# A change to a kernel

A Trainium2 kernel in raw Bass. Each change is traced through the code before it is run; then its result is given, and at the end why.

## The inputs

From the reference program:

~~~python
kernel_name = 'mk_gnn_preln_d2_gnn_r8_378f46'
~~~

The reference program's inputs, by name, type and shape:

~~~text
x: float32 [6250, 128]
src: int32 [200000]
dst: int32 [200000]
edge_attr_128: float32 [200000, 128]
L0_gnn_msg_W1: float32 [384, 128]
L0_gnn_msg_b1: float32 [128]
L0_gnn_msg_W2: float32 [128, 128]
L0_gnn_msg_b2: float32 [128]
L0_gnn_upd_W1: float32 [256, 128]
L0_gnn_upd_b1: float32 [128]
L0_gnn_upd_W2: float32 [128, 128]
L0_gnn_upd_b2: float32 [128]
L0_gnn_ln_gamma: float32 [128]
L0_gnn_ln_beta: float32 [128]
L1_gnn_W_l: float32 [128, 128]
L1_gnn_b_l: float32 [128]
L1_gnn_W_r: float32 [128, 128]
L1_gnn_b_r: float32 [128]
L1_gnn_att: float32 [4, 32]
L1_gnn_bias: float32 [128]
~~~

## The kernel

This version passes the check below. Parts that the changes do not touch are left out, as marked.

~~~python
from contextlib import ExitStack
import concourse.bass as bass
from concourse import mybir
F32 = mybir.dt.float32
BF16 = mybir.dt.bfloat16
I32 = mybir.dt.int32
I16 = mybir.dt.int16
ALU = mybir.AluOpType
ACT = mybir.ActivationFunctionType
P = 128
J = 4
EG = P * J
W = 32
H = 4
U = 8
NTB = 7
HALF = NTB * P // 2
BIG = 1.0e30
# ... lines 19 to 23 left out
SLOPE = 0.2
# ... lines 25 to 29 left out
def hold(eng, sem, count):
    if isinstance(count, int) and count <= 0:
        return
    eng.wait_ge(sem, count)
    if not isinstance(count, int):
        eng.sem_inc(GATES[str(eng.engine)], 1)
# ... lines 36 to 41 left out
        rnd = rnd - 1
# ... lines 43 to 47 left out
    for rnd in range(min(peel, full)):
# ... lines 49 to 55 left out
        last = full if rest else full - 1
# ... lines 57 to 68 left out
def gnn_program(nc, t):
    N = t["x"].shape[0]
    E = t["src"].shape[0]
# ... lines 72 to 76 left out
    NR = -(-E // (EG * U))
    G = NR * U
    NBLK = -(-G // P)
    while G % NBLK:
        NBLK += 1
    GB = G // NBLK
    LAST = N - (N // P) * P
# ... lines 84 to 86 left out
    k.NR, k.G, k.NBLK, k.GB, k.LAST = NR, G, NBLK, GB, LAST
    k.groups = -(-E // EG)
    k.tiles = -(-N // P)
# ... lines 90 to 93 left out
    with ExitStack() as ctx:
# ... lines 95 to 103 left out
        k.tab_l = dram("tab_l", [NP, P], F32)
        k.tab_r = dram("tab_r", [NP, P], F32)
        k.tab_r3 = dram("tab_r3", [NP, 3, P], BF16)
        k.tab_es = dram("tab_es", [H, NP], F32)
        k.dst_rows = dram("dst_rows", [G, EG], I16)
        k.X = sb("X", [P, NT, P], F32)
        k.HT = sb("HT", [P, NP + LEAD * P], F32)
        k.acc = sb("acc", [P, 2, NP], F32)
# ... lines 112 to 120 left out
        k.ident = sb("ident", [P, P], F32)
        k.ones = sb("ones", [P, P], F32)
# ... lines 123 to 135 left out
        k.eps = sb("eps", [P, 1], F32)
# ... lines 137 to 139 left out
        k.u1 = sb("u1", [P, 2, P], F32)
        k.u2 = sb("u2", [P, P], F32)
        k.wl = sb("wl", [P, P], F32)
        k.wr = sb("wr", [P, P], F32)
        k.wlr = sb("wlr", [P, 2, P], F32)
        k.w2u = sb("w2u", [P, P], F32)
        k.b2u = sb("b2u", [P, 1], F32)
        k.wsum = sb("wsum", [P, P], F32)
        k.ub2_bc = sb("ub2_bc", [P, P], F32)
# ... lines 149 to 151 left out
        k.gamma_bc = sb("gamma_bc", [P, P], F32)
        k.beta_bc = sb("beta_bc", [P, P], F32)
        k.blr_bc = sb("blr_bc", [P, 2, P], F32)
        k.ub1 = sb("ub1", [P, 1], F32)
        k.bl = sb("bl", [P, 1], F32)
        k.br = sb("br", [P, 1], F32)
        k.blr = sb("blr", [P, 1], F32)
        k.bias = sb("bias", [P, 1], F32)
# ... lines 160 to 162 left out
        k.att_wn = sb("att_wn", [P, P], F32)
        k.bank = [ctx.enter_context(nc.psum_tensor(f"bank{i}", [P, 512], F32)) for i in range(8)]
# ... lines 165 to 192 left out
def prelude(nc, t, k, ctx, sems, ring, xn, at, r1, spare, stats):
    E, G, GB, NBLK, NT = k.E, k.G, k.GB, k.NBLK, k.NT
# ... lines 195 to 226 left out
    def tiles(c):
        return slice(c * CH, c * CH + size(c))
    def wide(c):
        return slice(0, size(c) * P)
    def loaded(c):
        return next(n for n in range(len(cuts) - 1) if cuts[n + 1] > c * CH)
    n_x = [16 * ((min(b, nt) > a) + (bool(k.LAST) and a <= nt < b)) for a, b in zip(cuts, cuts[1:])]
    n_rows = 16 * (sum(1 for b in range(NBLK) if full > b * GB) + bool(rest))
# ... lines 235 to 338 left out
    def first_scalar(act):
# ... lines 340 to 342 left out
        for n in range(NC + 3):
# ... lines 344 to 351 left out
            if 0 <= n - 1 < NC:
# ... lines 353 to 355 left out
                for q in range(min(size(c), CH - 1)):
                    i = c * CH + q
                    last = act.activation(xn[c % 2][:, q, :], k.X[:, i, :], ACT.Identity, scale=rs[:, i:i + 1],
                                          bias=nm[:, i:i + 1])
# ... lines 360 to 375 left out
    def first_gpsimd(pool):
# ... lines 377 to 399 left out
        def scale(c):
# ... lines 401 to 491 left out
    def first_vector(dve, idx_ready):
        links = [0]
        def link(ins):
            links[0] += 1
            ins.then_inc(s["s_chain"], 1)
            dve.wait_ge(s["s_chain"], links[0])
# ... lines 498 to 506 left out
        for n in range(steps):
# ... lines 508 to 539 left out
            if 0 <= n - 1 < NC:
# ... lines 541 to 543 left out
                dve.scalar_tensor_tensor(out=nm[:, tiles(c)], in0=mv[:, tiles(c), 0], scalar=-1.0, in1=rs[:, tiles(c)],
                                         op0=ALU.mult, op1=ALU.mult).then_inc(s["a_nm"], 1)
# ... lines 546 to 596 left out
        for c in range(2):
            dve.wait_ge(s["a_bp"], c + 1)
            dve.tensor_tensor(bt[c][:, 0:early(c), :],
                              p_ab[c][:, 0:early(c) * P].rearrange("p (t d) -> p t d", d=P),
                              k.b1_bc[:].unsqueeze(1).to_broadcast([P, early(c), P]), ALU.add).then_inc(s["a_b"], 1)
        for c in range(2):
            dve.wait_ge(s["a_hi"], c + 1)
            dve.tensor_tensor(r1[c][:, 0:early(c), :], bt[c][:, 0:early(c), :], b3[c][:, 0:early(c), 0, :],
                              ALU.subtract).then_inc(s["a_r"], 1)
        for c in range(2):
            dve.wait_ge(s["a_mid"], c + 1)
            dve.tensor_tensor(b3[c][:, 0:early(c), 2, :], r1[c][:, 0:early(c), :], b3[c][:, 0:early(c), 1, :],
                              ALU.subtract).then_inc(s["a_lo"], 1)
# ... lines 610 to 633 left out
def stage_indices(dve, k, r, g, half):
    dve.tensor_copy(r.idx[half][:], k.src_t[:, bass.ds(g, U // 2), :]).then_inc(r.s_idx, 1)
def gather_rounds(pool, k, r, table, s_freed):
    def body(rnd, slots, _):
        for u in slots:
            g = rnd * U + u
            half, i = u // (U // 2), u % (U // 2)
# ... lines 641 to 652 left out
        self.groups = -(-k.E // EG)
# ... lines 654 to 661 left out
class Chain:
    def __init__(self, eng, sem, size, step):
        self.eng, self.sem, self.size, self.step, self.n = eng, sem, size, step, 0
    def link(self, ins):
        self.n += 1
        assert self.n <= self.size
        ins.then_inc(self.sem, 1)
        hold(self.eng, self.sem, self.step * self.size + self.n)
    def done(self):
# ... lines 671 to 683 left out
def general_hot(dve, k, hot, g, w):
    return dve.scalar_tensor_tensor(
        out=hot[:], in0=k.iota_w[:].unsqueeze(1).to_broadcast([P, J, W]), scalar=k.gen_base[:, bass.ds(w, 1)],
        in1=k.dst_t[:, bass.ds(g, 1), :].rearrange("p a j -> p (a j)").unsqueeze(2).to_broadcast([P, J, W]),
        op0=ALU.add, op1=ALU.is_equal)
def edges_mlp(nc, t, k):
    G, NR = k.G, k.NR
    ea = t["edge_attr_128"]
    full, rest = k.E // EG, k.E % EG
    with ExitStack() as ctx:
        sems = Sems(nc, ctx)
        r = edge_slots(ctx, nc, sems, "m", 2 * U)
# ... lines 696 to 702 stand in the diff
        attr_t = [sb(f"m_attr_t{q}", [P, EG], F32) for q in range(2)]
        hot_t = [sb(f"m_hot_t{q}", [P, EG], BF16) for q in range(2)]
        hot = [sb(f"m_hot{q}", [P, J, W], F32) for q in range(4)]
        pre = [sb(f"m_pre{q}", [P, EG], F32) for q in range(2)]
        hid = [sb(f"m_hid{q}", [P, J, P + 1], F32) for q in range(2)]
        part = [sb(f"m_part{q}", [P, P + 1], F32) for q in range(2)]
        p_attr, p_hid, p_sums = k.bank[0:2], k.bank[2:4], k.bank[4:6]
        p_part = [b[:, 0:P + 1] for b in p_sums]
        p_agg = [b[:, 2 * P:2 * P + 2 * W] for b in p_sums]
        p_t, p_y = k.bank[6], k.bank[7]
        tiles = sb("n_tiles", [P, 10, P], F32)
        hot_wide = hot[0][:].unsqueeze(1).rearrange("p a j w -> p a (j w)")
        tile_v, tile_u, tile_y, tile_t1, tile_hx, tile_zb, tile_zt, tile_r1 = (tiles[:, n] for n in range(8))
        tile_h, tile_hb, tile_ht, tile_b, tile_br, tile_t2 = tile_v, tile_v, tile_u, tile_y, tile_t1, tile_hx
        tile_rows = tiles[:, 8:10]
        tile_b3 = sb("n_b3", [P, 3, P], BF16)
        first_sync, store_early, first_scalar, first_gpsimd, first_tensor, first_vector = prelude(
            nc, t, k, ctx, sems, r.ring, [b[:].rearrange("p (t d) -> p t d", d=P) for b in attr_t],
            [b[:].rearrange("p (t d) -> p t d", d=P) for b in pre],
            [hid[1][:, :, 0:P], hot_wide],
            tiles[:].rearrange("p n d -> p (n d)"),
            hid[0][:].rearrange("p j d -> p (j d)")[:, 0:6 * k.NT])
        tile_r3 = sb("n_r3", [P, 3, P], BF16)
# ... lines 726 to 733 stand in the diff
            return bass.ds(b * P, P)
        def x_tile(b):
            return k.X[:, bass.ds(b, 1), :].rearrange("p a d -> p (a d)")
        def summed(b):
            return min((b + 1) * U + LATE, k.groups) if isinstance(b, int) else (b + 1) * U + LATE
        def lead(rnd):
            return None if isinstance(rnd, int) and rnd >= k.groups // U else rnd
        def pe_tile(pe, rnd, u):
            b, c, d = tile(rnd, 2), tile(rnd, 3), lead(rnd)
            if u == 4 and d is not None:
                hold(pe, s["n_hb"], d + 1)
                hold(pe, s["n_bb"], d)
                if b is not None:
                    hold(pe, s["n_ys"], b + 1)
                pe.matmul(p_y[:, 0:P], lhsT=tile_hb, rhs=k.w1[:, 1, :], start=True, stop=True).then_inc(s["n_bp"], 1)
            if u == 7 and d is not None:
                hold(pe, s["n_bb"], d + 1)
            if u == 0 and b is not None:
                hold(pe, s["m_agg"], summed(b))
                hold(pe, s["n_zb"], b)
                pe.matmul(p_t[:, 0:P], lhsT=k.u1[:, 0, :], rhs=k.HT[:, cols(b)], start=True, stop=False)
                pe.matmul(p_t[:, 0:P], lhsT=k.w2u[:], rhs=k.acc[:, 0, cols(b)], start=False, stop=True
                          ).then_inc(s["n_u"], 1)
            if u == 2 and b is not None:
                hold(pe, s["n_hx"], b + 1)
                hold(pe, s["n_ut"], b + 1)
                pe.matmul(p_y[:, 0:P], lhsT=tile_u, rhs=k.u2[:], start=True, stop=False)
                pe.matmul(p_y[:, 0:P], lhsT=tile_hx, rhs=k.ident[:], is_transpose=True, start=False,
# ... lines 762 to 768 stand in the diff
                hold(pe, s["n_mc"], b)
                pe.transpose(p_t[:, 0:P], tile_h, k.ident[:]).then_inc(s["n_hp"], 1)
            if u == 7 and b is not None:
                hold(pe, s["n_ht"], b + 1)
                pe.matmul(p_t[:, 0:P], lhsT=k.wlr[:, 0, :], rhs=tile_ht, start=True, stop=True)
                pe.matmul(p_t[:, P:2 * P], lhsT=k.wsum[:], rhs=tile_ht, start=True, stop=True)
                pe.matmul(p_y[:, 0:2 * P], lhsT=tile_ht, rhs=k.wlr[:].rearrange("p a d -> p (a d)"), start=True,
                          stop=True).then_inc(s["n_d"], 1)
        def act_tile(act, rnd, u):
            b, c, d = tile(rnd, 2), tile(rnd, 3), lead(rnd)
            if u == 3 and d is not None:
                if b is not None:
                    act.wait_ge(s["n_ut"], b + 1)
                after(act, s["n_bp"], d)
                act.activation(tile_hb, k.HT[:, bass.ds((d + LEAD) * P, P)], ACT.Copy).then_inc(s["n_hb"], 1)
            if u == 6 and d is not None:
                act.wait_ge(s["n_bb"], d + 1)
                after(act, s["n_bst"], 16 * d)
                act.activation(tile_b3[:, 0, :], tile_b, ACT.Copy).then_inc(s["n_bhi"], 1)
            if u == 7 and d is not None:
                act.wait_ge(s["n_br"], d + 1)
                act.activation(tile_b3[:, 1, :], tile_br, ACT.Copy).then_inc(s["n_bmid"], 1)
            if u == 1 and b is not None:
                act.activation(tile_hx, k.HT[:, cols(b)], ACT.Copy).then_inc(s["n_hx"], 1)
            if u == 1 and c is not None:
                act.wait_ge(s["n_d"], c + 1)
                act.activation(k.acc[:, 0, cols(c)], p_t[:, 0:P], ACT.Identity, bias=k.bl[:, 0:1])
                act.activation(tile_zb, p_t[:, P:2 * P], ACT.Identity, bias=k.blr[:, 0:1]).then_inc(s["n_zb"], 1)
                act.wait_ge(s["n_rows"], c + 1)
                after(act, s["n_rout"], 16 * c)
                act.activation(tile_r3[:, 0, :], tile_rows[:, 1, :], ACT.Copy).then_inc(s["n_hi"], 1)
            if u == 3 and c is not None:
                act.wait_ge(s["n_r1"], c + 1)
                act.activation(tile_r3[:, 1, :], tile_r1, ACT.Copy).then_inc(s["n_mid"], 1)
            if u == 4 and b is not None:
                act.wait_ge(s["n_var"], b + 1)
                act.activation(sd[:], mv[:, 1:2], ACT.Sqrt, bias=k.eps[:, 0:1]).then_inc(s["n_sd"], 1)
            if u == 5 and b is not None:
                act.wait_ge(s["n_var2"], b + 1)
                act.activation(sd2[:], mv2[:, 1:2], ACT.Sqrt, bias=k.eps[:, 0:1]).then_inc(s["n_sd2"], 1)
            if u == 5 and c is not None:
                act.wait_ge(s["n_m"], c + 1)
                act.activation(k.HT[:, cols(c)], p_t[:, 0:P], ACT.Copy).then_inc(s["n_mc"], 1)
            if u == 6 and b is not None:
                act.wait_ge(s["n_nm2"], b + 1)
                act.activation(tile_h, x_tile(b), ACT.Relu, scale=rs2[:, 0:1], bias=nm2[:, 0:1]
                               ).then_inc(s["n_h2"], 1)
            if u == 7 and b is not None:
                act.wait_ge(s["n_hp"], b + 1)
                act.activation(tile_ht, p_t[:, 0:P], ACT.Copy).then_inc(s["n_ht"], 1)
        def dve_tile(dve, rnd, u):
            b, c, d = tile(rnd, 2), tile(rnd, 3), lead(rnd)
            if u == 6 and d is not None:
                hold(dve, s["n_bhi"], d + 1)
                dve.tensor_tensor(tile_br, tile_b, tile_b3[:, 0, :], ALU.subtract).then_inc(s["n_br"], 1)
            if u == 7 and d is not None:
                hold(dve, s["n_bmid"], d + 1)
                dve.tensor_tensor(tile_b3[:, 2, :], tile_br, tile_b3[:, 1, :], ALU.subtract).then_inc(s["n_blo"], 1)
            if u == 2 and d is not None:
                dve.tensor_scalar(k.acc[:, :, bass.ds((d + 1) * P, P)], k.ones[:].unsqueeze(1).to_broadcast([P, 2, P]),
                                  0.0, None, ALU.mult).then_inc(s["n_clr"], 1)
            if u == 0 and c is not None:
                hold(dve, s["n_d"], c + 1)
                hold(dve, s["n_lout"], 16 * c)
                dve.tensor_tensor(tile_rows[:], p_y[:, 0:2 * P].rearrange("p (a d) -> p a d", a=2), k.blr_bc[:], ALU.add
                                  ).then_inc(s["n_rows"], 1)
            if u == 1 and b is not None:
                hold(dve, s["n_u"], b + 1)
                dve.scalar_tensor_tensor(out=tile_v, in0=k.acc[:, 1, cols(b)], scalar=k.b2u[:, 0:1], in1=p_t[:, 0:P],
                                         op0=ALU.mult, op1=ALU.add).then_inc(s["n_v"], 1)
                hold(dve, s["n_v"], b + 1)
                dve.tensor_scalar(tile_u, tile_v, k.ub1[:, 0:1], 0.0, ALU.add, ALU.max).then_inc(s["n_ut"], 1)
                dve.tensor_copy(k.acc[:, 1, cols(b)], k.ones[:])
            if u == 1 and c is not None:
                hold(dve, s["n_zb"], c + 1)
                dve.scalar_tensor_tensor(out=tile_zt, in0=tile_zb, scalar=SLOPE, in1=tile_zb, op0=ALU.mult,
                                         op1=ALU.max).then_inc(s["n_zt"], 1)
            if u == 2 and c is not None:
                hold(dve, s["n_hi"], c + 1)
                dve.tensor_tensor(tile_r1, tile_rows[:, 1, :], tile_r3[:, 0, :], ALU.subtract).then_inc(s["n_r1"], 1)
            if u == 3 and b is not None:
                hold(dve, s["n_y"], b + 1)
                dve.tensor_tensor(tile_y, p_y[:, 0:P], k.ub2_bc[:], ALU.add).then_inc(s["n_ys"], 1)
                hold(dve, s["n_ys"], b + 1)
                dve.bn_stats(st[:], tile_y).then_inc(s["n_st"], 1)
                hold(dve, s["n_st"], b + 1)
                dve.bn_aggr(mv[:], st[:]).then_inc(s["n_var"], 1)
                hold(dve, s["n_var"], b + 1)
                dve.scalar_tensor_tensor(out=tile_t1, in0=tile_y, scalar=mv[:, 0:1], in1=k.gamma_bc[:],
                                         op0=ALU.subtract, op1=ALU.mult).then_inc(s["n_t1"], 1)
            if u == 4 and b is not None:
                hold(dve, s["n_sd"], b + 1)
                dve.reciprocal(rs[:], sd[:]).then_inc(s["n_rs"], 1)
                hold(dve, s["n_rs"], b + 1)
                dve.scalar_tensor_tensor(out=tile_t2, in0=tile_t1, scalar=rs[:, 0:1], in1=k.beta_bc[:],
                                         op0=ALU.mult, op1=ALU.add).then_inc(s["n_t2"], 1)
                hold(dve, s["n_t2"], b + 1)
                dve.tensor_tensor(x_tile(b), x_tile(b), tile_t2, ALU.add).then_inc(s["n_x"], 1)
                hold(dve, s["n_x"], b + 1)
                dve.bn_stats(st2[:], x_tile(b)).then_inc(s["n_st2"], 1)
                hold(dve, s["n_st2"], b + 1)
                dve.bn_aggr(mv2[:], st2[:]).then_inc(s["n_var2"], 1)
            if u == 4 and c is not None:
                hold(dve, s["n_mid"], c + 1)
                dve.tensor_tensor(tile_r3[:, 2, :], tile_r1, tile_r3[:, 1, :], ALU.subtract).then_inc(s["n_lo"], 1)
            if u == 5 and b is not None:
                hold(dve, s["n_sd2"], b + 1)
                dve.reciprocal(rs2[:], sd2[:]).then_inc(s["n_rs2"], 1)
                hold(dve, s["n_rs2"], b + 1)
                dve.scalar_tensor_tensor(out=nm2[:], in0=mv2[:, 0:1], scalar=-1.0, in1=rs2[:], op0=ALU.mult,
                                         op1=ALU.mult).then_inc(s["n_nm2"], 1)
            if u == 5 and d is not None:
                hold(dve, s["n_bp"], d + 1)
                dve.tensor_tensor(tile_b, p_y[:, 0:P], k.b1_bc[:], ALU.add).then_inc(s["n_bb"], 1)
        def sp_left(sp, b):
            hold(sp, s["n_rows"], b + 1)
            sp.dma_start(k.tab_l[cols(b), :], tile_rows[:, 0, :]).then_inc(s["n_lout"], 16)
        def sp_right(sp, b):
            hold(sp, s["n_lo"], b + 1)
            sp.dma_start(k.tab_r3[cols(b), :, :], tile_r3[:]).then_inc(s["n_rout"], 16)
        def sp_ahead(sp, d):
# ... lines 890 to 896 stand in the diff
                sp.dma_start(attr[u][0:rest // J, :, :],
                             ea[g * EG:k.E, :].rearrange("(p j) d -> p j d", j=J)).then_inc(r.s_in[u], 16)
            else:
                sp.dma_start(attr[u][:], ea[bass.ds(g * EG, EG), :].rearrange("(p j) d -> p j d", j=J)
                             ).then_inc(r.s_in[u], 16)
            sp.dma_start(r.row[u][:], k.dst_rows[bass.ds(g, 1), :].to_broadcast([P, EG])).then_inc(r.s_in[u], 16)
        def load_targets(sp, g, u):
            n0 = sp.value_load(k.base_i[0:1, bass.ds(g, 1)], min_val=0, max_val=k.NP - W)
            sp.dma_start(r.win[u][:], k.tab_b3[bass.ds(n0, W), :, :].rearrange("w c d -> (w c) d")
                         ).then_inc(r.s_in[u], 16)
        n_in = 16 * 3
        gen = General(sems, k, "x", "in idx got attrp attr hp chain sum h hot aggp acc")
# ... lines 909 to 911 left out
        pre_b, pre_a, hid_g, hot_g = pre[0], pre[1], hid[0], hot[0]
# ... lines 913 to 949 left out
        def general_scalar(act):
            def group(g):
                hold(act, x["attrp"], g + 1)
                act.activation(attr_t[0][:], p_attr[0][:], ACT.Copy).then_inc(x["attr"], 1)
                hold(act, x["sum"], g + 1)
                act.activation(hid_g[:, :, 0:P], pre_b[:].rearrange("p (j d) -> p j d", d=P), ACT.Relu).then_inc(x["h"], 1)
            gen.each_group(act, group)
        def general_vector(dve):
            def group(g):
# ... lines 959 to 965 left out
                def window(w, step):
                    general_hot(dve, k, hot_g, g, w).then_inc(x["hot"], 1)
                    hold(dve, x["aggp"], step + 1)
                    cols = k.acc[:, :, bass.ds(w * W, W)]
                    dve.tensor_tensor(cols, cols, p_sums[0][:, 0:2 * W].rearrange("p (c w) -> p c w", c=2), ALU.add
                                      ).then_inc(x["acc"], 1)
# ... lines 972 to 974 left out
        with nc.Block() as block:
            @block.sync
            def _(sp):
                first_sync(sp)
                sp.wait_ge(k.s_flag, 1)
                with sp.If(is_fast(sp, k)):
                    def body(rnd, slots, _):
# ... lines 982 to 988 left out
                        for u in slots:
                            g = rnd * U + u
                            hold(sp, s["m_hp"], g + 1 - U)
                            load_edges(sp, g, u)
                            if u == 0:
                                if not (isinstance(rnd, int) and rnd < 2):
                                    sp_ahead(sp, rnd - 2)
                                    hold(sp, s["n_bst"], 16 * (rnd - 2))
                            load_targets(sp, g, u)
                            if not (isinstance(rnd, int) and rnd < 4):
                                if u == 2:
                                    sp_left(sp, rnd - 4)
# ... lines 1001 to 1012 stand in the diff
            @block.gpsimd
            def _(pool):
                first_gpsimd(pool)
                with pool.If(is_fast(pool, k)):
                    gather_rounds(pool, k, r, k.tab_a, s["m_sum"])
                with pool.Else():
                    general_gpsimd(pool)
            @block.tensor
            def _(pe):
                first_tensor(pe)
                with pe.If(is_fast(pe, k)):
                    def body(rnd, slots, tail):
                        for u in slots:
# ... lines 1026 to 1032 left out
                            if at := before(rnd, u, 1, tail):
# ... lines 1034 to 1043 left out
                                last.then_inc(s["m_hp"], 1)
                            if at := before(rnd, u, 2, tail):
                                g, q = at[0] * U + at[1], at[1]
                                hold(pe, s["m_h"], g + 1)
                                hold(pe, s["m_agg"], g - 1)
                                for j in range(J):
                                    last = pe.matmul(p_sums[q % 2][j * W:(j + 1) * W, 0:P + 1], lhsT=hot[q % 4][:, j, :],
                                                     rhs=hid[q % 2][:, j, :], start=True, stop=True,
                                                     tile_position=(0, j * W))
                                last.then_inc(s["m_partp"], 1)
                            if at := before(rnd, u, 3, tail):
                                g, q = at[0] * U + at[1], at[1]
                                hold(pe, s["m_part"], g + 1)
                                pe.matmul(p_agg[q % 2][:, 0:W], lhsT=part[q % 2][:, 0:P], rhs=k.diag_w[:],
                                          start=True, stop=True)
                                pe.matmul(p_agg[q % 2][:, W:2 * W], lhsT=part[q % 2][:, P:P + 1].to_broadcast([P, P]),
                                          rhs=k.diag_w[:], start=True, stop=True).then_inc(s["m_aggp"], 1)
                            if not tail:
                                pe_tile(pe, rnd, u)
# ... lines 1063 to 1068 stand in the diff
            @block.scalar
            def _(act):
                first_scalar(act)
                with act.If(is_fast(act, k)):
                    act.wait_ge(s["m_ones"], 1)
                    def body(rnd, slots, tail):
                        for u in slots:
                            if not tail:
# ... lines 1077 to 1079 left out
                                after(act, s["m_hp"], g - 1)
                                act.activation(attr_t[u % 2][:], p_attr[u % 2][:], ACT.Copy).then_inc(s["m_attr"], 1)
                            if at := before(rnd, u, 1, tail):
                                g, q = at[0] * U + at[1], at[1]
                                after(act, s["m_sum"], g + 1)
                                after(act, s["m_partp"], g - 1)
                                act.activation(hid[q % 2][:, :, 0:P], pre[q % 2][:].rearrange("p (j d) -> p j d", d=P),
                                               ACT.Relu).then_inc(s["m_h"], 1)
                            if at := before(rnd, u, 2, tail):
                                g, q = at[0] * U + at[1], at[1]
                                after(act, s["m_partp"], g + 1)
                                after(act, s["m_aggp"], g - 1)
                                act.activation(part[q % 2][:], p_part[q % 2], ACT.Copy
                                               ).then_inc(s["m_part"], 1)
# ... lines 1094 to 1099 stand in the diff
            def _(dve):
                def idx_ready(dve):
                    for half in range(2):
                        stage_indices(dve, k, r, half * (U // 2), half)
                first_vector(dve, idx_ready)
                for q in range(2):
                    last = dve.memset(hid[q][:, :, P:P + 1], 1.0)
                last.then_inc(s["m_ones"], 1)
                with dve.If(is_fast(dve, k)):
                    def body(rnd, slots, tail):
                        for u in slots:
                            if not tail:
                                g = rnd * U + u
                                hold(dve, r.s_in[u], n_in * (rnd + 1))
                                hold(dve, s["m_hp"], g - 1)
# ... lines 1115 to 1117 left out
                                dve.scalar_tensor_tensor(
# ... lines 1119 to 1121 left out
                                    .to_broadcast([P, J, W]), op0=ALU.add, op1=ALU.is_equal).then_inc(s["m_masks"], 1)
                            if at := before(rnd, u, 1, tail):
# ... lines 1124 to 1127 left out
                                dve.tensor_tensor(pre[q % 2][:], p_hid[q % 2][:],
                                                  r.got[q][:].rearrange("p j d -> p (j d)"), ALU.add).then_inc(s["m_sum"], 1)
                                if q % (U // 2) == U // 2 - 1:
                                    stage_indices(dve, k, r, g + 1 + U // 2, q // (U // 2))
                            if at := before(rnd, u, 3, tail):
# ... lines 1133 to 1135 left out
                                if u == 3 and not tail and lead(rnd) is not None:
                                    hold(dve, s["n_clr"], rnd + 1)
                                hold(dve, s["m_agg"], g)
                                dve.tensor_tensor(k.acc[:, :, bass.ds(n0, W)], k.acc[:, :, bass.ds(n0, W)],
                                                  p_agg[q % 2].rearrange("p (c w) -> p c w", c=2),
                                                  ALU.add).then_inc(s["m_agg"], 1)
                            if not tail:
                                dve_tile(dve, rnd, u)
# ... lines 1144 to 1149 stand in the diff
        sems.clear()
def nodes_middle(nc, t, k, sems):
    N2 = NTB * P
    halves = [slice(0, HALF), slice(HALF, N2)]
    with ExitStack() as ctx:
        s = sems.named("b_aggp b_agg b_up b_u b_updp b_y b_yt b_st b_var b_sd b_rs b_nm b_yn b_g b_bt b_x b_st2 "
                       "b_var2 b_sd2 b_rs2 b_nm2 b_h2 b_h2p b_h2t b_xp b_xr b_xl b_kept b_zb b_z b_esp b_es b_rp "
                       "b_lp b_lrow b_rrow b_hi b_r b_mid b_lo b_out")
        def sb(name, shape, dt=F32):
# ... lines 1159 to 1185 left out
        def both(buf, first):
# ... lines 1187 to 1189 left out
        with nc.Block() as block:
# ... lines 1191 to 1248 left out
            def _(act):
                with act.If(is_slow(act, k)):
                    def body(_, at_):
# ... lines 1252 to 1257 left out
                        if j is not None:
                            hold(act, s["b_var"], j + 1)
                            act.activation(sd[:], mv[:, :, 1], ACT.Sqrt, bias=k.eps[:, 0:1]).then_inc(s["b_sd"], 1)
# ... lines 1261 to 1265 left out
                        if j is not None:
                            hold(act, s["b_nm"], j + 1)
                            for q in range(NTB):
                                last = act.activation(yn[:, q, :], tile_of(2, q), ACT.Identity, scale=rs[:, q:q + 1],
                                                      bias=nm[:, q:q + 1])
                            last.then_inc(s["b_yn"], 1)
                        if l is not None:
                            hold(act, s["b_xp"], l + 1)
                            hold(act, s["b_kept"], l)
                            for b, cols in enumerate(halves):
                                last = act.activation(xrt[:, cols], k.bank[6 + b][:, 0:HALF], ACT.Identity,
                                                      bias=k.br[:, 0:1])
                            last.then_inc(s["b_xr"], 1)
                            for b, cols in enumerate(halves):
                                last = act.activation(xlt[:, cols], k.bank[4 + b][:, 0:HALF], ACT.Identity,
                                                      bias=k.bl[:, 0:1])
                            last.then_inc(s["b_xl"], 1)
                        if j is not None:
                            hold(act, s["b_var2"], j + 1)
                            act.activation(sd2[:], mv2[:, :, 1], ACT.Sqrt, bias=k.eps[:, 0:1]).then_inc(s["b_sd2"], 1)
# ... lines 1286 to 1291 left out
                        if j is not None:
                            hold(act, s["b_nm2"], j + 1)
                            hold(act, s["b_h2p"], j)
                            for q in range(NTB):
                                last = act.activation(h2[:, q, :], k.X[:, bass.ds(j * NTB + q, 1), :], ACT.Relu,
                                                      scale=rs2[:, q:q + 1], bias=nm2[:, q:q + 1])
# ... lines 1298 to 1401 left out
def edges_attention(nc, t, k, sems):
    G, NR = k.G, k.NR
    with ExitStack() as ctx:
# ... lines 1405 to 1438 left out
        def act_den(act, b, done=0):
# ... lines 1440 to 1514 left out
        def general_tensor(pe):
            def group(g):
                hold(pe, y["got"], 16 * 2 * J * (g + 1))
                for j in range(J):
                    for v in range(2):
                        last = pe.matmul(p_z[0][:, j * P:(j + 1) * P], lhsT=got[v][:, j, :], rhs=k.ident[:],
                                         is_transpose=True, start=(v == 0), stop=(v == 1))
# ... lines 1522 to 1626 left out
        with nc.Block() as block:
# ... lines 1628 to 1653 left out
            def _(pe):
                with pe.If(is_fast(pe, k)):
                    def body(rnd, slots, tail):
                        for u in slots:
# ... lines 1658 to 1665 left out
                            if at := before(rnd, u, 1, tail):
# ... lines 1667 to 1671 left out
                                for j in range(J):
# ... lines 1673 to 1675 left out
                                    last = pe.matmul(p_z[q % 2][:, e], lhsT=r.got[q][:, j, :], rhs=k.ident[:],
                                                     is_transpose=True, start=False, stop=True)
# ... lines 1678 to 1707 left out
            def _(act):
                act.wait_ge(s["t_tiny"], 1)
                with act.If(is_fast(act, k)):
                    def body(rnd, slots, tail):
                        for u in slots:
# ... lines 1713 to 1724 left out
                            if at := before(rnd, u, 3, tail):
# ... lines 1726 to 1728 left out
                                act.activation(a_row[q % 2][:], logit[q % 2][:], ACT.Exp, scale=-1.0,
                                               bias=den_max[q % 4][:, 1:2], accum_out=den_max[q % 4][:, 0:1]
# ... lines 1731 to 1736 left out
                            if at := before(rnd, u, 1, tail):
# ... lines 1738 to 1740 left out
                                act.activation(pen[q % 4][:], hot_t[q % 2][:], ACT.Identity, bias=big[:, 0:1],
                                               scale=-BIG).then_inc(s["t_pen"], 1)
# ... lines 1743 to 1755 left out
            def _(dve):
                dve.memset(tiny[:], TINY).then_inc(s["t_tiny"], 1)
                with dve.If(is_fast(dve, k)):
# ... lines 1759 to 1761 left out
                    def body(rnd, slots, tail):
                        for u in slots:
# ... lines 1764 to 1781 left out
                            if at := before(rnd, u, 3, tail):
# ... lines 1783 to 1786 left out
                                dve.tensor_tensor_reduce(out=logit[q % 2][:], in0=p_e[q % 2][:], in1=pen[q % 4][:],
                                                         scale=1.0, scalar=3.0e38, op0=ALU.add, op1=ALU.min,
# ... lines 1789 to 1858 left out
~~~

## The check

Each version is built for the chip and then run in the instruction-level simulator with its race detector on. The run must end, and the outputs must be finite and agree with the reference within bounds. A version can fail by a data race, a semaphore race, a deadlock, NaN or inf, wrong values, a read of memory that it has not written, or a refusal by the build. The simulator fills memory that was never written with NaN and refuses most reads of bytes that still belong to an earlier tile. The race detector takes semaphore waits and drains, with what follows from them, as order. Queue order serves between TensorE's matmuls and transposes, except in the row-tile case below; on another engine it does not order a compute instruction's write after an earlier compute instruction's read, whatever the distance. It also counts as data races, when nothing orders them, two engines on one PSUM bank and 32-partition quadrant, reads included; two matmuls from different row tiles of one tiling mode into one bank and quadrant; and two Pool instructions in which different Q7 cores both read or both write the same 16 partitions, the cores being counted from each operand's start partition. A wait on an engine's compute instruction covers its earlier compute instructions. Most reads of SBUF or PSUM bytes last written under another tensor's name are refused, padding included.

## Change 1, to the kernel above

~~~diff
--- before.py
+++ after.py
@@ -696,7 +696,7 @@
         s = sems.named("m_masks m_ones m_attrp m_attr m_hp m_sum m_h m_partp m_part m_aggp m_agg "
                        "n_hx n_u n_v n_ut n_y n_ys n_st n_var n_t1 n_sd n_rs n_t2 n_x n_st2 n_var2 n_sd2 n_rs2 n_nm2 n_h2 "
                        "n_hp n_ht n_d n_zb n_rows n_hi n_zt n_m n_mc n_r1 n_mid n_lo n_lout n_rout n_hb n_bp n_bb n_bhi "
-                       "n_br n_bmid n_blo n_bst n_clr")
+                       "n_br n_bmid n_blo n_bst n_clr n_dt n_al")
         def sb(name, shape, dt):
             return ctx.enter_context(nc.sbuf_tensor(name, shape, dt))
         attr = [r.ring[:, U + u] for u in range(U)]
@@ -726,8 +726,138 @@
         st, st2 = sb("n_st", [P, 6], F32), sb("n_st2", [P, 6], F32)
         mv, mv2 = sb("n_mv", [P, 2], F32), sb("n_mv2", [P, 2], F32)
         sd, sd2, rs, rs2, nm2 = (sb("n_" + n, [P, 1], F32) for n in ("sd", "sd2", "rs", "rs2", "nm2"))
+        alone = k.tiles - 2
+        both = slice(alone * P, k.tiles * P)
+        pair_v, pair_u = (pre[0][:, n * 2 * P:(n + 1) * 2 * P] for n in range(2))
+        pair_hx, pair_ht = (pre[1][:, n * 2 * P:(n + 1) * 2 * P] for n in range(2))
+        pair_y, pair_t1 = (hid[0][:, 2 * n:2 * n + 2, 0:P] for n in range(2))
+        pair_t2, pair_h = (hid[1][:, 2 * n:2 * n + 2, 0:P] for n in range(2))
+        pair_rows = attr_t[0][:].rearrange("p (t a d) -> p t a d", t=2, a=2)
+        pair_zb, pair_zt = (attr_t[1][:, n * 2 * P:(n + 1) * 2 * P] for n in range(2))
+        pair_r1 = tiles[:, 6:8]
+        pair_r3 = attr[0].bitcast(BF16).rearrange("p j d -> p (j d)")[:, 0:6 * P].rearrange("p (t c d) -> p t c d", t=2, c=3)
+        small = hot[0][:].rearrange("p j w -> p (j w)")
+        pair_st, pair_st2 = (small[:, n * 12:(n + 1) * 12].rearrange("p (t n) -> p t n", t=2) for n in range(2))
+        pair_mv, pair_mv2 = (small[:, 24 + n * 4:28 + n * 4].rearrange("p (t n) -> p t n", t=2) for n in range(2))
+        pair_sd, pair_sd2, pair_rs, pair_rs2, pair_nm2 = (small[:, 32 + n * 2:34 + n * 2] for n in range(5))
+        pair_x = k.X[:, alone:k.tiles, :]
+        def half(q):
+            return slice(q * P, (q + 1) * P)
+        def pe_pair(pe):
+            pe.wait_ge(s["m_agg"], k.groups)
+            pe.wait_ge(s["n_mc"], alone)
+            pe.wait_ge(s["n_rows"], alone)
+            pe.matmul(p_t[:, 0:2 * P], lhsT=k.u1[:, 0, :], rhs=k.HT[:, both], start=True, stop=False)
+            pe.matmul(p_t[:, 0:2 * P], lhsT=k.w2u[:], rhs=k.acc[:, 0, both], start=False, stop=True
+                      ).then_inc(s["n_u"], 1)
+            pe.wait_ge(s["n_hx"], alone + 1)
+            pe.wait_ge(s["n_ut"], alone + 1)
+            for q in range(2):
+                pe.matmul(p_y[:, half(q)], lhsT=pair_u[:, half(q)], rhs=k.u2[:], start=True, stop=False)
+                last = pe.matmul(p_y[:, half(q)], lhsT=pair_hx[:, half(q)], rhs=k.ident[:], is_transpose=True,
+                                 start=False, stop=True)
+            last.then_inc(s["n_y"], 1)
+            pe.wait_ge(s["n_h2"], alone + 1)
+            for q in range(2):
+                last = pe.transpose(p_t[:, half(q)], pair_h[:, q, :], k.ident[:])
+            last.then_inc(s["n_hp"], 1)
+            pe.wait_ge(s["n_ht"], alone + 1)
+            for q in range(2):
+                last = pe.matmul(p_y[:, q * 2 * P:(q + 1) * 2 * P], lhsT=pair_ht[:, half(q)],
+                                 rhs=k.wlr[:].rearrange("p a d -> p (a d)"), start=True, stop=True)
+            last.then_inc(s["n_d"], 1)
+            pe.matmul(p_t[:, 0:2 * P], lhsT=k.wlr[:, 0, :], rhs=pair_ht, start=True, stop=True)
+            pe.matmul(p_t[:, 2 * P:4 * P], lhsT=k.wsum[:], rhs=pair_ht, start=True, stop=True).then_inc(s["n_dt"], 1)
+            pe.wait_ge(s["n_zt"], alone + 1)
+            pe.wait_ge(s["n_al"], 1)
+            pe.matmul(p_t[:, 0:2 * P], lhsT=k.att_wn[:], rhs=pair_zt, start=True, stop=True).then_inc(s["n_m"], 1)
+        def act_pair(act):
+            act.wait_ge(s["m_sum"], k.groups)
+            act.activation(pair_hx, k.HT[:, both], ACT.Copy).then_inc(s["n_hx"], 1)
+            act.wait_ge(s["n_var"], alone + 1)
+            act.activation(pair_sd, pair_mv[:, :, 1], ACT.Sqrt, bias=k.eps[:, 0:1]).then_inc(s["n_sd"], 1)
+            act.wait_ge(s["n_var2"], alone + 1)
+            act.activation(pair_sd2, pair_mv2[:, :, 1], ACT.Sqrt, bias=k.eps[:, 0:1]).then_inc(s["n_sd2"], 1)
+            act.wait_ge(s["n_nm2"], alone + 1)
+            for q in range(2):
+                last = act.activation(pair_h[:, q, :], pair_x[:, q, :], ACT.Relu, scale=pair_rs2[:, q:q + 1],
+                                      bias=pair_nm2[:, q:q + 1])
+            last.then_inc(s["n_h2"], 1)
+            act.wait_ge(s["n_hp"], alone + 1)
+            act.activation(pair_ht, p_t[:, 0:2 * P], ACT.Copy).then_inc(s["n_ht"], 1)
+            act.wait_ge(s["n_dt"], 1)
+            act.activation(pair_zb, p_t[:, 2 * P:4 * P], ACT.Identity, bias=k.blr[:, 0:1]).then_inc(s["n_zb"], 1)
+            act.activation(k.acc[:, 0, both], p_t[:, 0:2 * P], ACT.Identity, bias=k.bl[:, 0:1]).then_inc(s["n_al"], 1)
+            act.wait_ge(s["n_rows"], alone + 1)
+            act.activation(pair_r3[:, :, 0, :], pair_rows[:, :, 1, :], ACT.Copy).then_inc(s["n_hi"], 1)
+            act.wait_ge(s["n_r1"], alone + 1)
+            act.activation(pair_r3[:, :, 1, :], pair_r1, ACT.Copy).then_inc(s["n_mid"], 1)
+            act.wait_ge(s["n_m"], alone + 1)
+            act.activation(k.HT[:, both], p_t[:, 0:2 * P], ACT.Copy).then_inc(s["n_mc"], 1)
+        def dve_pair(dve):
+            def link(ins, done):
+                ins.then_inc(s[done], 1)
+                dve.wait_ge(s[done], alone + 1)
+            def wide(vec):
+                return vec[:].unsqueeze(1).to_broadcast([P, 2, P])
+            dve.wait_ge(s["n_u"], alone + 1)
+            dve.wait_ge(s["m_h"], k.groups)
+            link(dve.scalar_tensor_tensor(out=pair_v, in0=k.acc[:, 1, both], scalar=k.b2u[:, 0:1], in1=p_t[:, 0:2 * P],
+                                          op0=ALU.mult, op1=ALU.add), "n_v")
+            dve.tensor_scalar(pair_u, pair_v, k.ub1[:, 0:1], 0.0, ALU.add, ALU.max).then_inc(s["n_ut"], 1)
+            dve.tensor_copy(k.acc[:, 1, both].rearrange("p (t d) -> p t d", d=P), wide(k.ones))
+            dve.wait_ge(s["n_y"], alone + 1)
+            dve.wait_ge(s["m_partp"], k.groups)
+            link(dve.tensor_tensor(pair_y, p_y[:, 0:2 * P].rearrange("p (t d) -> p t d", d=P), wide(k.ub2_bc), ALU.add),
+                 "n_ys")
+            for q in range(2):
+                last = dve.bn_stats(pair_st[:, q, :], pair_y[:, q, :])
+            link(last, "n_st")
+            for q in range(2):
+                last = dve.bn_aggr(pair_mv[:, q, :], pair_st[:, q, :])
+            link(last, "n_var")
+            for q in range(2):
+                last = dve.scalar_tensor_tensor(out=pair_t1[:, q, :], in0=pair_y[:, q, :], scalar=pair_mv[:, q, 0:1],
+                                                in1=k.gamma_bc[:], op0=ALU.subtract, op1=ALU.mult)
+            last.then_inc(s["n_t1"], 1)
+            dve.wait_ge(s["n_sd"], alone + 1)
+            link(dve.reciprocal(pair_rs, pair_sd), "n_rs")
+            dve.wait_ge(s["n_t1"], alone + 1)
+            for q in range(2):
+                last = dve.scalar_tensor_tensor(out=pair_t2[:, q, :], in0=pair_t1[:, q, :], scalar=pair_rs[:, q:q + 1],
+                                                in1=k.beta_bc[:], op0=ALU.mult, op1=ALU.add)
+            link(last, "n_t2")
+            link(dve.tensor_tensor(pair_x, pair_x, pair_t2, ALU.add), "n_x")
+            for q in range(2):
+                last = dve.bn_stats(pair_st2[:, q, :], pair_x[:, q, :])
+            link(last, "n_st2")
+            for q in range(2):
+                last = dve.bn_aggr(pair_mv2[:, q, :], pair_st2[:, q, :])
+            link(last, "n_var2")
+            dve.wait_ge(s["n_sd2"], alone + 1)
+            link(dve.reciprocal(pair_rs2, pair_sd2), "n_rs2")
+            dve.scalar_tensor_tensor(out=pair_nm2, in0=pair_mv2[:, :, 0], scalar=-1.0, in1=pair_rs2, op0=ALU.mult,
+                                     op1=ALU.mult).then_inc(s["n_nm2"], 1)
+            dve.wait_ge(s["n_d"], alone + 1)
+            dve.wait_ge(s["m_hp"], k.groups)
+            dve.tensor_tensor(pair_rows, p_y[:].rearrange("p (t a d) -> p t a d", t=2, a=2),
+                              k.blr_bc[:].unsqueeze(1).to_broadcast([P, 2, 2, P]), ALU.add).then_inc(s["n_rows"], 1)
+            dve.wait_ge(s["n_zb"], alone + 1)
+            dve.scalar_tensor_tensor(out=pair_zt, in0=pair_zb, scalar=SLOPE, in1=pair_zb, op0=ALU.mult, op1=ALU.max
+                                     ).then_inc(s["n_zt"], 1)
+            dve.wait_ge(s["n_hi"], alone + 1)
+            dve.tensor_tensor(pair_r1, pair_rows[:, :, 1, :], pair_r3[:, :, 0, :], ALU.subtract).then_inc(s["n_r1"], 1)
+            dve.wait_ge(s["n_mid"], alone + 1)
+            dve.tensor_tensor(pair_r3[:, :, 2, :], pair_r1, pair_r3[:, :, 1, :], ALU.subtract).then_inc(s["n_lo"], 1)
+        def sp_pair(sp):
+            sp.wait_ge(s["n_rows"], alone + 1)
+            sp.dma_start(k.tab_l[both, :].rearrange("(t p) d -> p t d", p=P), pair_rows[:, :, 0, :]
+                         ).then_inc(s["n_lout"], 16)
+            sp.wait_ge(s["n_lo"], alone + 1)
+            sp.dma_start(k.tab_r3[both, :, :].rearrange("(t p) c d -> p t c d", p=P), pair_r3
+                         ).then_inc(s["n_rout"], 16)
         def tile(rnd, lag):
-            if isinstance(rnd, int) and not 0 <= rnd - lag < k.tiles:
+            if isinstance(rnd, int) and not 0 <= rnd - lag < alone:
                 return None
             return rnd - lag
         def cols(b):
@@ -762,7 +892,7 @@
                           stop=True).then_inc(s["n_y"], 1)
             if u == 3 and c is not None:
                 hold(pe, s["n_zt"], c + 1)
-                hold(pe, s["n_v"], min(c + 2, k.tiles) if isinstance(c, int) else c + 2)
+                hold(pe, s["n_v"], min(c + 2, alone) if isinstance(c, int) else c + 2)
                 pe.matmul(p_t[:, 0:P], lhsT=k.att_wn[:], rhs=tile_zt, start=True, stop=True).then_inc(s["n_m"], 1)
             if u == 6 and b is not None:
                 hold(pe, s["n_h2"], b + 1)
@@ -890,7 +1020,7 @@
             hold(sp, s["n_blo"], d + 1)
             sp.dma_start(k.tab_b3[bass.ds((d + LEAD) * P, P), :, :], tile_b3[:]).then_inc(s["n_bst"], 16)
         def rest_slots():
-            for v in range(NR * U - 1, (k.tiles + 4) * U):
+            for v in range(NR * U - 1, (alone + 3) * U):
                 yield v // U, v % U
         def load_edges(sp, g, u):
             if isinstance(g, int) and g == full:
@@ -1001,12 +1131,13 @@
                                 if u == 6:
                                     sp_right(sp, rnd - 4)
                     rounds(sp, k.groups, body, 0, 4)
-                    for b in range(NR - 4, k.tiles):
+                    for b in range(NR - 4, alone):
                         sp_left(sp, b)
                         sp_right(sp, b)
+                    sp_pair(sp)
                     sp.wait_ge(s["n_bst"], 16 * (k.groups // U - 1))
-                    sp.wait_ge(s["n_lout"], 16 * k.tiles)
-                    sp.wait_ge(s["n_rout"], 16 * k.tiles)
+                    sp.wait_ge(s["n_lout"], 16 * (alone + 1))
+                    sp.wait_ge(s["n_rout"], 16 * (alone + 1))
                 with sp.Else():
                     k.general_rows[2](sp)
                     general_sync(sp)
@@ -1063,6 +1194,7 @@
                     rounds(pe, k.groups, body, 3, 3)
                     for rnd, u in rest_slots():
                         pe_tile(pe, rnd, u)
+                    pe_pair(pe)
                 with pe.Else():
                     k.general_rows[0](pe)
                     general_tensor(pe)
@@ -1094,6 +1226,7 @@
                     rounds(act, k.groups, body, 2, 4)
                     for rnd, u in rest_slots():
                         act_tile(act, rnd, u)
+                    act_pair(act)
                 with act.Else():
                     general_scalar(act)
             @block.vector
@@ -1144,6 +1277,7 @@
                     rounds(dve, k.groups, body, 3, 4)
                     for rnd, u in rest_slots():
                         dve_tile(dve, rnd, u)
+                    dve_pair(dve)
                 with dve.Else():
                     k.general_rows[1](dve)
                     general_vector(dve)
~~~

### Trace

**Step 1. The hunks.**
- Names: semaphores `n_dt` and `n_al` are added.
- Views: `alone = k.tiles - 2` and `both`. Pair buffers lie over `pre[0..1]`, `hid[0..1]`, `attr_t[0..1]`, `tiles[:, 6:8]`, `attr[0]` as BF16, and `hot[0]`.
- `pe_pair`, `act_pair`, `dve_pair`, `sp_pair`: the last two tiles run together, with `p_t` (bank 6) and `p_y` (bank 7) at up to 512 columns.
- `tile()` bound: `k.tiles` becomes `alone`.
- `pe_tile` u == 3: the `n_v` cap becomes `alone`.
- `rest_slots`: the end moves from `(k.tiles + 4) * U` to `(alone + 3) * U`.
- SP: row stores run to `alone`, then `sp_pair`; final counts are `16 * (alone + 1)`.
- Each engine calls its pair function after its rest slots.

**Step 2. Do the shorter rest slots still reach every single tile?** The last c is `alone - 1`, at rnd = `alone + 2`; the range ends after u = 7 of that round. The last b is `alone - 1`, at rnd `alone + 1`. All c work (u 0 to 5) and b work (u 0 to 7) is inside. If `tiles` equals NR, `alone` = NR - 2, and the range covers u = 7 of round NR - 1 and round NR. A loop-variable `rnd` skips the bound in `tile()`; there b reaches about NR - 4, under NR - 2. `summed(b)` and the one-tile-per-round scheme suggest near equality. SP's int rounds reach b = NR - 5 unguarded, also under `alone` in that case.

**Step 3. The `n_v` cap.** At c = `alone - 1` the wait is min(`alone + 1`, `alone`) = `alone`, given by tile `alone - 1`. The pair's `n_v` comes only after `pe_pair` starts, so a larger cap would have hung; this one does not.

**Step 4. Semaphore walk of the pair.** PE waits `m_agg` = groups, `n_mc` = alone, `n_rows` = alone; the first comes from the edge groups, the other two from single tiles. PE gives `n_u`; DVE gives `n_v`, `n_ut`; ACT gives `n_hx`; PE gives `n_y`. DVE gives `n_ys`, `n_st`, `n_var`, `n_t1`; ACT `n_sd`; DVE `n_rs` through `n_var2`; ACT `n_sd2`; DVE `n_nm2`; ACT `n_h2`; PE `n_hp`; ACT `n_ht`; PE `n_d`, `n_dt`. DVE then gives `n_rows` without needing ACT. ACT gives `n_zb`, `n_al`, then waits `n_rows`. DVE gives `n_zt`; PE waits `n_zt` and `n_al` and gives `n_m`. ACT `n_hi`, DVE `n_r1`, ACT `n_mid`, DVE `n_lo`, ACT `n_mc`. Every wait has an earlier source, so there is no cycle. Each pair stage adds one increment, matching `alone + 1`.

**Step 5. Does ACT overwrite `pre[1]` over its own earlier read?** `pair_hx` is written after `act.wait_ge(s["m_sum"], k.groups)`, which covers only DVE's writes. ACT itself read `pre[1]` for `hid`, and queue order does not order that. In the rest slots, though, ACT runs `act.wait_ge(s["n_d"], c + 1)` with c = `alone - 1`. PE issues that `n_d` at u = 7 of round NR - 1, after its edge loop and so after `hold(pe, s["m_h"], g + 1)` for the last group. The read is ordered before the write, under the near-equality of step 2.

**Step 6. The other reused SBUF.**
- `pre[0]`: DVE waits `m_h` = groups before `pair_v`.
- `hid[0]`, `hid[1]`, `hot[0]`: `dve.wait_ge(s["m_partp"], k.groups)` stands before `pair_y`, and PE's last reads precede that count. ACT's `pair_sd` and `pair_h` follow through `n_var` and `n_nm2`.
- `attr_t[0]`: DVE waits `m_hp` = groups before `pair_rows`; ACT's rule `after(act, s["m_hp"], g - 1)` shows that this count frees `attr_t`.
- `attr_t[1]`: ACT's `pair_zb` follows `n_dt`, later on PE than the last `m_hp`.
- `attr[0]`: ACT writes `pair_r3` after `n_rows`, itself after `m_hp`; SP loads a ring slot again only on `m_hp`, the same sign of release.
- `tiles[:, 6:8]`: the old `tile_zt` read by PE ended before `n_mc` = alone. The old `tile_r1` read by DVE is covered by DVE's own `link` waits, since a wait on a compute instruction covers the engine's earlier compute instructions.

**Step 7. `hot[0]` offsets.** The tile has J * W = 128 words. Statistics take 0:24, mean and variance 24:32, five two-word vectors 32:42. Nothing overlaps.

**Step 8. Bank 6.** After `n_mc` = alone, ACT's reads are over; the last single `n_v` was held by PE at u == 3. DVE reads for `pair_v`, and PE rewrites with transposes after `n_h2`, which depends on `n_v`. ACT reads for `pair_ht`; PE waits `n_ht` before the two 256-column matmuls. ACT reads both halves after `n_dt`, `zb` first; `n_al` on the second covers the first, and PE waits it before the attention matmul. ACT reads again after `n_m`. No two engines meet in the bank.

**Step 9. Bank 7.** `n_rows` = alone frees it. DVE reads 0:256 after `n_y`. PE writes 0:512 after `n_ht`, downstream of `n_ys`. DVE reads it after `n_d`, while PE writes bank 6 only. The Trainium skill's PSUM page says a starting matmul clears written bits over the bank but keeps data: in the `p_y` loop half 0 has finished its accumulation before half 1 starts, so its sum stands. The same holds for bank 6.

**Step 10. `acc` and `HT`.** PE reads `acc[:, 0, both]` after all groups. DVE sets `acc[:, 1, both]` to ones after the linked `n_v` read. ACT writes `acc[:, 0, both]` after `n_dt`, far after `n_u`. ACT's final `HT[:, both]` write waits `n_m`; PE had waited `n_hx`, so ACT's own read is done too.

**Step 11. Same-engine chains on DVE.** `pair_v`, `pair_y`, statistics, `t2`, `x`, `rs2` go through `link`; `t1` is awaited before `t2`; `pair_u` has no DVE reader. `pair_r1` is read by DVE after `n_mid`, which ACT gave after `n_r1`. `pair_zb` halves do not overlap `pair_zt`.

**Step 12. Stores.** Singles 0 to alone - 1 plus one pair give `16 * (alone + 1)` on both counts. Could the pair's store meet an earlier partial wait? DVE's last `n_lout` wait, `16 * (alone - 1)`, ends before pair rows exist; ACT's last `n_rout` wait likewise. The final full counts leave no ambiguity.

**Step 13. Operand legality.** Matmuls have at most 256 moving columns, each output in one 2 KiB bank. `pair_rows` uses three free dims, within the three-dim tensor-tensor layout. `pair_r3` needs 768 of 1024 BF16 words of `attr[0]`. One PSUM input per DVE instruction. The `bitcast` on a ring slice and the semaphore total rest on unprinted lines; two more names is little growth.

**Step 14. Forecast.** No fault was found. The riskiest access is ACT's `pair_hx` write over `pre[1]`, closed by the rest-slot `n_d` wait. The remaining doubt is `tiles` against NR and the `bitcast` view. The version is forecast to pass.

Verdict before the run: it passes the check (chance of passing: 79 in 100).

### Result

The version passed the check. It also gave the right result on a Trainium2 chip.

## Why change 1 passed

A near version failed with a data race:

~~~text
PsumBankConflict: PSUM bank conflict (core 0): PE WRITE(bank6) and the earlier Activation READ(bank6) both use PSUM bank 6, partitions 0-31, and nothing orders them: the earlier instruction is Activation instruction #1877 and engine PE is only synchronized with Activation instructions through #1876.
Prior Instruction I-4084 : ACT Activation out=[dt.float32@acc_set+6016:[[12608, 128], [1, 256]]] in=[dt.float32@bank6_set:[[512, 128], [1, 256]], dt.float32@bl_set:[[1, 128], [1, 1]], 1, 0] func=ActivationFunctionType.Identity  update:S[n_al]++1
[cut]
~~~

From that version to this one:

~~~diff
--- before.py
+++ after.py
@@ -770,4 +770,5 @@
             pe.matmul(p_t[:, 2 * P:4 * P], lhsT=k.wsum[:], rhs=pair_ht, start=True, stop=True).then_inc(s["n_dt"], 1)
             pe.wait_ge(s["n_zt"], alone + 1)
+            pe.wait_ge(s["n_al"], 1)
             pe.matmul(p_t[:, 0:2 * P], lhsT=k.att_wn[:], rhs=pair_zt, start=True, stop=True).then_inc(s["n_m"], 1)
         def act_pair(act):
~~~

The near version broke at PSUM bank 6, just before the attention matmul. ACT first reads `p_t[:, 2 * P:4 * P]` into `pair_zb` (`n_zb`), then reads `p_t[:, 0:2 * P]` into `k.acc[:, 0, both]` (`n_al`). PE then overwrites `p_t[:, 0:2 * P]`. Its wait on `n_zt` passes through DVE to `n_zb`, so it covers only ACT's first read. `pe.wait_ge(s["n_al"], 1)` covers the second; since a wait on a compute instruction covers the engine's earlier compute instructions, it covers both reads.

The near version lacks exactly that line. Its message names a PE write of bank 6 against the ACT instruction that updates `n_al`, reading 256 bank columns with bias `bl`. PE was synchronized only through #1876, which is likely the `n_zb` activation, and not with #1877.

The deciding rule, from the check and from the Trainium skill's page on PSUM, is that two engines on one bank and quadrant need an order. That page reports collisions as real chip errors. In the near version the overwritten columns are also the very ones being read. The near version on a chip: not run.

The trace in hindsight. The forecast was right. Step 8 decided it: "`n_al` on the second covers the first, and PE waits it before the attention matmul" is the line that the near version lacks. Step 14 ranked the `pair_hx` write as riskiest; the near run shows a failure at the bank 6 wait instead.

Recounted: 42 words used of 128 in `hot[0]`, 768 of 1024 BF16 elements in `attr[0]`, and final store counts of `16 * (alone + 1)`.

Steps 2 and 5 rested on a guess that `k.tiles` is near NR, and step 6 inferred the release of `attr_t` and `attr[0]` from printed waits on `m_hp`, since PE's reads stand in left-out lines. The pass settles, for the inputs run, the `bitcast` view, the semaphore total and that the rounds reach every tile; it does not show the value of `k.tiles` or of NR.

To carry over. When one engine reads two halves of a PSUM bank in separate instructions and another engine then rewrites the bank, check that the writer's wait reaches the last read, and not only the read that feeds its operand.
